# First version of a hand-synchronised five-engine kernel: group norm, dynamic 3x3 convolution and residual, then group norm, grouped 3x3 convolution and residual, pipelined over 32 images

A Trainium2 kernel in raw Bass, reviewed for correctness before it was run.

## The reference

~~~python
import numpy as np
import jax
import jax.numpy as jnp
def _softmax(x, axis=-1):
    return jax.nn.softmax(x, axis=axis)
def _gelu(x):
    return jax.nn.gelu(x, approximate=True)
def _silu(x):
    return jax.nn.silu(x)
def _sigmoid(x):
    return jax.nn.sigmoid(x)
def _layernorm(x, axis=-1, eps=1e-5):
    m = jnp.mean(x, axis=axis, keepdims=True)
    v = jnp.var(x, axis=axis, keepdims=True)
    return (x - m) / jnp.sqrt(v + eps)
def _scatter_add(tgt, idx, src, axis=0):
    return tgt.at[idx].add(src)
def _segment_sum(src, seg, n):
    return jax.ops.segment_sum(src, seg, n)
kernel_name = 'mk_conv_preact_d2_conv_nchw512_6dc32e'
def setup_inputs(seed: int = 0):
    np.random.seed(seed)
    _w = jnp.asarray
    def _rec_inputs():
        import jax
        import jax.numpy as jnp
        _gk = jax.random.key(seed)
        x = -9.26e-05 + 0.9999 * jax.random.normal(jax.random.fold_in(_gk, 1), (32, 512, 48, 48), jnp.float32)
        return x
    x = _rec_inputs()
    def _L0_conv_setup():
        import jax, jax.numpy as jnp
        import numpy as np
        K = 3
        M = 4
        key = jax.random.key(seed)
        ks = jax.random.split(key, 10)
        N, C, H, W = (32, 512, 48, 48)
        Cm = C // M
        P = 512
        sc = 0.05
        x = jax.random.normal(ks[0], (N, C, H, W), jnp.float32)
        Wc = jax.random.normal(ks[1], (Cm, C), jnp.float32) * sc
        bc = jax.random.normal(ks[2], (Cm,), jnp.float32) * sc
        Wkk = jax.random.normal(ks[3], (K * K,), jnp.float32) * sc
        bkk = jax.random.normal(ks[4], (K * K,), jnp.float32) * sc
        Wck = jax.random.normal(ks[5], (Cm, 2), jnp.float32) * sc
        bck = jax.random.normal(ks[6], (Cm,), jnp.float32) * sc
        b_ad = jax.random.normal(ks[7], (Cm,), jnp.float32) * sc
        Wf = jax.random.normal(ks[8], (P, Cm), jnp.float32) * sc
        bf = jax.random.normal(ks[9], (P,), jnp.float32) * sc
        return {'x': x, 'Wc': Wc, 'bc': bc, 'Wkk': Wkk, 'bkk': bkk, 'Wck': Wck, 'bck': bck, 'b_ad': b_ad, 'Wf': Wf, 'bf': bf}
    _L0_conv_all = _L0_conv_setup()
    _L0_conv_in = {k: v for k, v in _L0_conv_all.items() if k in ('Wc', 'bc', 'Wkk', 'bkk', 'Wck', 'bck', 'b_ad', 'Wf', 'bf', )}
    del _L0_conv_all
    def _L1_conv_setup():
        import jax, jax.numpy as jnp
        import numpy as np
        key = jax.random.key(seed)
        k1, k2 = jax.random.split(key)
        B, Cin, Cout, K, H, W = (32, 16, 16, 3, 256, 256)
        x = jax.random.normal(k1, (1, B * Cin, H, W), dtype=jnp.float32)
        kernels = jax.random.normal(k2, (B * Cout, Cin, K, K), dtype=jnp.float32)
        return {'x': x, 'kernels': kernels, 'batch_size': B}
    _L1_conv_all = _L1_conv_setup()
    _L1_conv_in = {k: v for k, v in _L1_conv_all.items() if k in ('kernels', )}
    del _L1_conv_all
    return {
        "x": x,
        "L0_conv_Wc": _L0_conv_in["Wc"],
        "L0_conv_bc": _L0_conv_in["bc"],
        "L0_conv_Wkk": _L0_conv_in["Wkk"],
        "L0_conv_bkk": _L0_conv_in["bkk"],
        "L0_conv_Wck": _L0_conv_in["Wck"],
        "L0_conv_bck": _L0_conv_in["bck"],
        "L0_conv_b_ad": _L0_conv_in["b_ad"],
        "L0_conv_Wf": _L0_conv_in["Wf"],
        "L0_conv_bf": _L0_conv_in["bf"],
        "L1_conv_kernels": _L1_conv_in["kernels"],
    }
def reference(x, L0_conv_Wc, L0_conv_bc, L0_conv_Wkk, L0_conv_bkk, L0_conv_Wck, L0_conv_bck, L0_conv_b_ad, L0_conv_Wf, L0_conv_bf, L1_conv_kernels):
    import jax
    import jax.numpy as jnp
    def _L0_conv_ref(x, Wc, bc, Wkk, bkk, Wck, bck, b_ad, Wf, bf):
        import jax, jax.numpy as jnp
        import numpy as np
        K = 3
        M = 4
        N, C, H, W = x.shape
        Cm = Wc.shape[0]
        k = K
        pad = (k - 1) // 2
        f = jax.nn.relu(jnp.einsum('oc,nchw->nohw', Wc, x) + bc[None, :, None, None])
        gk1 = jax.nn.relu(jnp.mean(x, axis=(2, 3)) @ Wc.T + bc)
        g_kern = (gk1[:, :, None] * Wkk[None, None, :] + bkk[None, None, :]).reshape(N, Cm, k, k)
        xm = x.reshape(N, C, k, H // k, k, W // k).max(axis=(3, 5))
        sk = jax.nn.relu(jnp.einsum('oc,nckl->nokl', Wc, xm) + bc[None, :, None, None])
        gs = jnp.stack([g_kern, sk], axis=2)
        dynW = jax.nn.relu(jnp.einsum('oj,ncjkl->nockl', Wck, gs) + bck[None, :, None, None, None])
        def conv_one(fn, wn):
            return jax.lax.conv_general_dilated(fn[None], wn, window_strides=(1, 1), padding=[(pad, pad), (pad, pad)])[0]
        y = jax.vmap(conv_one)(f, dynW) + b_ad[None, :, None, None]
        out = jnp.einsum('oc,nchw->nohw', Wf, y) + bf[None, :, None, None]
        return out
    def _L1_conv_ref(x, kernels, batch_size):
        import jax, jax.numpy as jnp
        import numpy as np
        return jax.lax.conv_general_dilated(x, kernels, window_strides=(1, 1), padding='SAME', dimension_numbers=('NCHW', 'OIHW', 'NCHW'), feature_group_count=batch_size)
    def _gn(v, G=32, eps=1e-5):
        B_, C_, H_, W_ = v.shape
        g = v.reshape(B_, G, C_ // G, H_, W_)
        m = jnp.mean(g, axis=(2, 3, 4), keepdims=True)
        s = jnp.var(g, axis=(2, 3, 4), keepdims=True)
        return ((g - m) / jnp.sqrt(s + eps)).reshape(v.shape)
    def _ln_c(v, eps=1e-6):
        m = jnp.mean(v, axis=1, keepdims=True)
        s = jnp.var(v, axis=1, keepdims=True)
        return (v - m) / jnp.sqrt(s + eps)
    def _ln_t(v, eps=1e-5):
        m = jnp.mean(v, axis=-1, keepdims=True)
        s = jnp.var(v, axis=-1, keepdims=True)
        return (v - m) / jnp.sqrt(s + eps)
    def _to_tokens(v):
        B_, C_, H_, W_ = v.shape
        return v.reshape(B_, C_, H_ * W_).transpose(0, 2, 1)
    def _from_tokens(t, like):
        B_, C_, H_, W_ = like.shape
        return t.transpose(0, 2, 1).reshape(B_, C_, H_, W_)
    x = x + _L0_conv_ref(_gn(x), L0_conv_Wc, L0_conv_bc, L0_conv_Wkk, L0_conv_bkk, L0_conv_Wck, L0_conv_bck, L0_conv_b_ad, L0_conv_Wf, L0_conv_bf)
    x = x + _L1_conv_ref(_gn(x), L1_conv_kernels, 32)
    return x
_drawn_inputs = setup_inputs
def setup_inputs(seed=0):
    import zlib
    import numpy as np
    out = dict(_drawn_inputs(seed))
    spreads = {}
    factors = {'L0_conv_bc': 8.0,
     'L0_conv_Wkk': 64.0,
     'L0_conv_bkk': 27.782,
     'L0_conv_b_ad': 44.279,
     'L0_conv_bf': 24.515}
    for name, (base, spread) in spreads.items():
        noise = np.random.default_rng([zlib.crc32(name.encode()), seed]).standard_normal(out[name].shape)
        drawn = base * np.exp(spread * noise) if base else spread * noise
        out[name] = jnp.asarray(drawn.astype(out[name].dtype))
    for name, factor in factors.items():
        out[name] = (out[name] * factor).astype(out[name].dtype)
    return out
~~~

## The kernel

A first version; none has passed the check yet.

The kernel runs both layers for each image. It overlaps the grouped convolution of image n-1 with the 1x1, dynamic 3x3 and 1x1 chain of image n. Matmul operands are split into high and low parts (float32r for the first layer, scaled fp16 for the second) to stay near fp32 accuracy. The intermediate image passes through DRAM, so that eight input rows by sixteen channels fill the 128 partitions and each band yields six output rows. All ordering is explicit: semaphores count monotonically and every per-image wait target is computed from the image index.

~~~python
from contextlib import ExitStack
import concourse.bass as bass
from concourse import mybir
F32 = mybir.dt.float32
F32R = mybir.dt.float32r
F16 = mybir.dt.float16
ALU = mybir.AluOpType
ACT = mybir.ActivationFunctionType
AX = mybir.AxisListType
P = 128
N, C, H, W = 32, 512, 48, 48
Q = C // P
PX = H * W
CM = 128
TAPS = 9
GC = 16
GQ = P // GC
G = C // GC
OR_ = 6
IR = OR_ + 2
NB = H // OR_
M6 = OR_ * GC
BW = NB * W
SLOTS = H + 2
TILES = [(0, 10), (10, 10), (20, 10), (30, 10), (40, 8)]
NT = len(TILES)
MAXW = 480
UNITS = NT * Q
EPS = 1e-5
XSCALE = 256.0
WSCALE = 8192.0
XS_RING, HL_RING, U_RING = 3, 4, 2
C_BANKS = 3
EARLY = 3
PX_BLOCK = 16
def row_parts(r0, rows):
    out, r = [], r0
    while r < r0 + rows:
        e = min(r0 + rows, (r // OR_ + 1) * OR_)
        out.append((r, e - r))
        r = e
    return out
PARTS = [row_parts(r0, rows) for r0, rows in TILES]
PART_SUM = [sum(len(p) for p in PARTS[:t]) for t in range(NT + 1)]
X1_OPS = Q * PART_SUM[NT]
def x1_count(t, c):
    return Q * PART_SUM[t] + (c + 1) * len(PARTS[t])
def partition_of(p):
    return GC * {0: 6, 7: 7}.get(p, p - 1)
T_SLOT = [0, 1, 2, 0]
def build(nc, x, wct, bc, wkk, bkk, wck, bck, b_ad, wft, bf, kt, out):
    x_d = x.rearrange("n (q p) h w -> n p q (h w)", q=Q)
    scratch = nc.dram_tensor("x1_rows", (N, C, SLOTS, W), F32, kind="Internal").ap()
    sc_w = scratch.rearrange("n (q p) s w -> n p q (s w)", q=Q)
    sc_r = scratch.rearrange("n (q j c) s w -> n q c j (s w)", q=Q, c=GC)
    with ExitStack() as ctx:
        def sb(name, shape, dt=F32):
            return ctx.enter_context(nc.sbuf_tensor(name, shape, dt))
        def bank(name):
            return ctx.enter_context(nc.psum_tensor(name, [P, 512], F32))
        def sem(name):
            return ctx.enter_context(nc.semaphore(name))
        xb = sb("xb", [P, Q, PX])
        x1b = sb("x1b", [P, Q, OR_, NB, W])
        mrow = sb("mrow", [P, Q, W])
        tb = sb("tb", [P, 3, GQ, NB, W])
        fh = sb("fh", [P, H + 2, W + 2], F32R)
        fl = sb("fl", [P, H + 2, W + 2], F32R)
        k_h = sb("k_h", [P, G, 3, M6], F16)
        k_l = sb("k_l", [P, G, 3, M6], F16)
        xs = sb("xs", [P, XS_RING, 2, MAXW], F32R)
        yp = sb("yp", [P, 2, 2, MAXW], F32R)
        hl = sb("hl", [P, HL_RING, 2, NB, W + 2], F16)
        un = sb("un", [P, U_RING, NB, W])
        dynh = sb("dynh", [P, TAPS, CM], F32R)
        dynl = sb("dynl", [P, TAPS, CM], F32R)
        dtmp = sb("dtmp", [P, TAPS, CM])
        wc = sb("wc", [P, Q, CM])
        wch = sb("wch", [P, Q, CM], F32R)
        wcl = sb("wcl", [P, Q, CM], F32R)
        wfh = sb("wfh", [P, C], F32R)
        wfl = sb("wfl", [P, C], F32R)
        rows = sb("rows", [P, 3, CM])
        ind = sb("ind", [P, GQ, GC])
        ones = sb("ones", [P, P])
        bmat = sb("bmat", [P, CM], F32R)
        onesr = sb("onesr", [P, W], F32R)
        ind8 = sb("ind8", [P, GQ])
        bcc = sb("bcc", [P, 1])
        badc = sb("badc", [P, 1])
        bfc = sb("bfc", [P, Q])
        kk9 = sb("kk9", [P, 2, TAPS])
        eps = sb("eps", [P, 2])
        kout = sb("kout", [P, 4])
        bst = sb("bst", [P, Q, NT, 6])
        mv = sb("mv", [P, Q, 2])
        cent = sb("cent", [P, Q, TAPS + 1])
        mx = sb("mx", [P, Q, TAPS])
        negm = sb("negm", [P, Q])
        va = sb("va", [P, 6, Q])
        ggs = sb("ggs", [P, TAPS + 1])
        gk = sb("gk", [P, TAPS])
        sums = sb("sums", [P, Q, PART_SUM[NT]])
        nmean = sb("nmean", [P, Q])
        m2 = sb("m2", [P, Q])
        vb = sb("vb", [P, 3, Q])
        spread = sb("spread", [P, 2, Q, GQ])
        vt = sb("vt", [P, 5, G])
        s_t = sb("s_t", [P, G])
        b_t = sb("b_t", [P, G])
        pac = [bank(f"pac{i}") for i in range(C_BANKS)]
        pb = [bank(f"pb{i}") for i in range(2)]
        pd = [bank(f"pd{i}") for i in range(2)]
        ps = bank("ps")
        const_in = sem("const_in")
        kt_in = sem("kt_in")
        x_in = [sem(f"x_in{c}") for c in range(Q)]
        t_in = [sem(f"t_in{c}") for c in range(Q)]
        x1_out = sem("x1_out")
        stored = [sem(f"stored{c}") for c in range(Q)]
        pool_const = sem("pool_const")
        kmax_all = sem("kmax_all")
        kmax_part = sem("kmax_part")
        vec_const = sem("vec_const")
        dve_const = sem("dve_const")
        dve_prep = sem("dve_prep")
        dve_dyn = sem("dve_dyn")
        dve_stat = sem("dve_stat")
        prep_done = sem("prep_done")
        stat_ready = sem("stat_ready")
        stat_mm = sem("stat_mm")
        stat_mm2 = sem("stat_mm2")
        stat_ready2 = sem("stat_ready2")
        sd_done = sem("sd_done")
        sd2_done = sem("sd2_done")
        negm_done = sem("negm_done")
        wc_done = sem("wc_done")
        dyn_done = sem("dyn_done")
        st_done = sem("st_done")
        mrow_done = sem("mrow_done")
        nmean_done = sem("nmean_done")
        xs_hi = sem("xs_hi")
        xs_lo = sem("xs_lo")
        a_mm = sem("a_mm")
        f_hi = sem("f_hi")
        f_lo = sem("f_lo")
        b_mm = sem("b_mm")
        y_hi = sem("y_hi")
        y_lo = sem("y_lo")
        c_mm = sem("c_mm")
        x1_done = sem("x1_done")
        sq_done = sem("sq_done")
        u_done = sem("u_done")
        hl_hi = sem("hl_hi")
        hl_lo = sem("hl_lo")
        d_mm = sem("d_mm")
        out_done = sem("out_done")
        def f32(ap):
            return ap.bitcast(F32)
        wcs = dtmp[:, 0:Q, :]
        stage = tb[:, :, :, :, :].rearrange("p a j b w -> p (a j b w)").rearrange("p (g m) -> p g m", m=M6)
        stage_flat = tb[:, :, :, :, :].rearrange("p a j b w -> p (a j b w)")
        kh_flat = k_h[:, :, :, :].rearrange("p g t m -> p (g t m)")
        kl_flat = k_l[:, :, :, :].rearrange("p g t m -> p (g t m)")
        def t_slot(c):
            return tb[:, T_SLOT[c], :, :, :]
        def reached(eng, semaphore, value):
            if not isinstance(value, int) or value > 0:
                eng.wait_ge(semaphore, value)
        def images(eng, step):
            step(0, d=False)
            step(1)
            with eng.Fori(2, N - 1) as n:
                step(n)
            step(N - 1, more=False)
        block = ctx.enter_context(nc.Block())
        @block.sync
        def _(sp):
            def load_x(n):
                reached(sp, x1_done, n * X1_OPS)
                for c in range(Q):
                    sp.dma_start(xb[:, c, :], x_d[n, :, c, :]).then_inc(x_in[c], 16)
            def write_x1(n):
                sp.wait_ge(x1_done, (n + 1) * X1_OPS)
                sp.wait_ge(mrow_done, n + 1)
                dst = sc_w[n]
                src = x1b[:, :, :, :, :].rearrange("p q k b w -> p q (k b w)")
                sp.dma_start(dst[:, :, 0:BW], src[:, :, 0:BW]).then_inc(x1_out, 16)
                sp.dma_start(dst[:, :, BW:BW + W], mrow[:, :, :]).then_inc(x1_out, 16)
                sp.dma_start(dst[:, :, BW + W:5 * BW + W], src[:, :, BW:5 * BW]).then_inc(x1_out, 16)
                sp.dma_start(dst[:, :, 5 * BW + W:5 * BW + 2 * W], mrow[:, :, :]).then_inc(x1_out, 16)
                sp.dma_start(dst[:, :, 5 * BW + 2 * W:], src[:, :, 5 * BW:]).then_inc(x1_out, 16)
            def load_t(n, c):
                if c == 0:
                    sp.wait_ge(x1_out, (n + 1) * 80)
                if c == 3:
                    sp.wait_ge(stored[0], (n + 1) * 16)
                else:
                    reached(sp, stored[3 if c == 0 else c], n * 16)
                for p in range(IR):
                    at = {0: 5 * BW + W, 1: 0, 7: W}.get(p, (p - 1) * BW + W)
                    k = partition_of(p)
                    sp.dma_start(t_slot(c)[k:k + GC].rearrange("c j b w -> c j (b w)"),
                                 sc_r[n, c, :, :, at:at + BW]).then_inc(t_in[c], 16)
            def store(n, c):
                sp.wait_ge(out_done, n * G + (c + 1) * GQ)
                sp.dma_start(out[n, c], t_slot(c)[0:M6].rearrange("p j b w -> p (j b w)")).then_inc(stored[c], 16)
            def d_first(n):
                for c in range(3):
                    load_t(n, c)
                store(n, 0)
                load_t(n, 3)
            def step(n, d=True, more=True):
                if d:
                    d_first(n - 1)
                if more:
                    load_x(n + 1)
                write_x1(n)
                if d:
                    for c in range(1, Q):
                        store(n - 1, c)
            load_x(0)
            for dst, src in ((wc[:, :, :], wct), (dtmp[:, 0:4, :].rearrange("p a b -> p (a b)"), wft),
                             (rows[:, 0, :], wck[0].partition_broadcast(P)), (rows[:, 1, :], wck[1].partition_broadcast(P)),
                             (rows[:, 2, :], bck.partition_broadcast(P)), (kk9[:, 0, :], wkk.partition_broadcast(P)),
                             (kk9[:, 1, :], bkk.partition_broadcast(P)), (bcc[:, :], bc.rearrange("(p a) -> p a", a=1)),
                             (badc[:, :], b_ad.rearrange("(p a) -> p a", a=1)), (bfc[:, :], bf),
                             (dtmp[0:1, Q, :], bc.rearrange("(a p) -> a p", a=1)),
                             (dtmp[32:33, Q, :], bc.rearrange("(a p) -> a p", a=1))):
                sp.dma_start(dst, src).then_inc(const_in, 16)
            sp.wait_ge(vec_const, 1)
            for p in range(IR):
                lo, hi = max(0, p - 2), min(OR_ - 1, p)
                k, at = partition_of(p), 2 - p + lo
                sp.dma_start(stage[k:k + GC, :, lo * GC:(hi + 1) * GC],
                             kt[:, :, at * GC:(at + hi - lo + 1) * GC]).then_inc(kt_in, 16)
            sp.wait_ge(vec_const, 3)
            images(sp, step)
            d_first(N - 1)
            for c in range(1, Q):
                store(N - 1, c)
            for c in range(Q):
                sp.wait_ge(stored[c], N * 16)
        @block.gpsimd
        def _(pool):
            pool.memset(ind[:, :, :], 1.0 / GC).then_inc(pool_const, 1)
            pool.memset(ind8[:, :], 1.0).then_inc(pool_const, 1)
            pool.wait_ge(pool_const, 2)
            for n, (base, mult, step_) in enumerate(((0, 1, -GC), (GC - 1, -1, GC))):
                pool.affine_select(out=ind[:, :, :], in_=ind[:, :, :], compare_op=ALU.is_ge, fill=0.0, base=base,
                                   pattern=[[step_, GQ], [0, GC]], channel_multiplier=mult).then_inc(pool_const, 1)
                pool.affine_select(out=ind8[:, :], in_=ind8[:, :], compare_op=ALU.is_ge, fill=0.0, base=base,
                                   pattern=[[step_, GQ]], channel_multiplier=mult).then_inc(pool_const, 1)
                pool.wait_ge(pool_const, 4 + 2 * n)
            pool.wait_ge(kmax_part, 1)
            pool.partition_all_reduce(kout[:, 1:2], kout[:, 0:1], P, bass.bass_isa.ReduceOp.max).then_inc(kmax_all, 1)
            def d_groups(n, groups):
                for g in groups:
                    pool.wait_ge(hl_hi, n * G + g + 1)
                    pool.tensor_tensor(hl[:, g % HL_RING, 1, :, 1:W + 1], un[:, g % U_RING], hl[:, g % HL_RING, 0, :, 1:W + 1],
                                       ALU.subtract).then_inc(hl_lo, 1)
            def step(n, d=True, more=True):
                if d:
                    d_groups(n - 1, range(G))
            images(pool, step)
            d_groups(N - 1, range(G))
        @block.scalar
        def _(act):
            def d_groups(n, groups):
                for g in groups:
                    if g % GQ == 0:
                        act.wait_ge(t_in[g // GQ], (n + 1) * 16 * IR)
                    if g == 0:
                        act.wait_ge(st_done, n + 1)
                    reached(act, hl_lo, n * G + g - U_RING + 1)
                    act.activation(un[:, g % U_RING], t_slot(g // GQ)[:, g % GQ], ACT.Identity,
                                   bias=b_t[:, g:g + 1], scale=s_t[:, g:g + 1]).then_inc(u_done, 1)
                    act.wait_ge(u_done, n * G + g + 1)
                    reached(act, d_mm, n * G + g - HL_RING + 1)
                    act.activation(hl[:, g % HL_RING, 0, :, 1:W + 1], un[:, g % U_RING], ACT.Copy).then_inc(hl_hi, 1)
            def f_high(n, t):
                r0, nr = TILES[t]
                act.wait_ge(a_mm, n * UNITS + Q * (t + 1))
                if t == 0:
                    reached(act, b_mm, n * NT)
                act.activation(fh[:, r0 + 1:r0 + 1 + nr, 1:W + 1], pac[t % 2][:, 0:nr * W].rearrange("p (r w) -> p r w", w=W),
                               ACT.Relu).then_inc(f_hi, 1)
            def a_phase(n, d):
                for t, (r0, nr) in enumerate(TILES):
                    for c in range(Q):
                        i = t * Q + c
                        if i == 0:
                            act.wait_ge(negm_done, n + 1)
                            reached(act, sq_done, n * Q)
                        reached(act, a_mm, n * UNITS + i - XS_RING + 1)
                        act.activation(xs[:, i % XS_RING, 0, 0:nr * W], xb[:, c, r0 * W:(r0 + nr) * W], ACT.Identity,
                                       bias=negm[:, c:c + 1]).then_inc(xs_hi, 1)
                    if t:
                        f_high(n, t - 1)
                    if d and t == 2:
                        root_second(n - 1)
                if d:
                    d_groups(n - 1, range(EARLY))
                f_high(n, NT - 1)
            def y_high(n, t):
                nr = TILES[t][1]
                act.wait_ge(b_mm, n * NT + t + 1)
                reached(act, c_mm, n * UNITS + Q * (t - 1) if t >= 2 else n * UNITS)
                act.activation(yp[:, t % 2, 0, 0:nr * W], pb[t % 2][:, 0:nr * W], ACT.Identity,
                               bias=badc[:, 0:1]).then_inc(y_hi, 1)
            def square(n, c):
                if c == 0:
                    act.wait_ge(nmean_done, n + 1)
                reached(act, sq_done, n * Q + c)
                act.activation(xs[:, :, :, :].rearrange("p a b m -> p (a b m)")[:, 0:PX], x1b[:, c].rearrange("p k b w -> p (k b w)"),
                               ACT.Square, bias=nmean[:, c:c + 1], accum_out=m2[:, c:c + 1]).then_inc(sq_done, 1)
            def root_first(n):
                act.wait_ge(stat_mm, 3 * n + 2)
                act.activation(va[:, 3, :], ps[:, 8:8 + Q], ACT.Sqrt, bias=eps[:, 0:1]).then_inc(sd_done, 1)
            def root_second(n):
                act.wait_ge(stat_mm2, 2 * n + 2)
                act.activation(vt[:, 0, :], ps[:, 96:96 + G], ACT.Sqrt, bias=eps[:, 1:2],
                               scale=XSCALE ** -2).then_inc(sd2_done, 1)
            def step(n, d=True, more=True):
                a_phase(n, d)
                if d:
                    d_groups(n - 1, range(EARLY, GQ))
                for t in range(NT - 1):
                    y_high(n, t)
                if d:
                    d_groups(n - 1, range(GQ, GQ + EARLY))
                y_high(n, NT - 1)
                at = GQ + EARLY
                for c in range(Q):
                    if d:
                        d_groups(n - 1, range(at, at + 3))
                        at += 3
                    square(n, c)
                if d:
                    d_groups(n - 1, range(at, G))
                if more:
                    root_first(n + 1)
            act.wait_ge(vec_const, 3)
            root_first(0)
            images(act, step)
            root_second(N - 1)
            d_groups(N - 1, range(G))
        @block.vector
        def _(vec):
            def chain(semaphore, n, per_image):
                count = [0]
                def go(ins):
                    count[0] += 1
                    assert count[0] <= per_image
                    ins.then_inc(semaphore, 1)
                    vec.wait_ge(semaphore, n * per_image + count[0])
                return go
            def constants():
                go = chain(dve_const, 0, 8)
                vec.memset(f32(fh[:, :, :]), 0.0)
                vec.memset(f32(fl[:, :, :]), 0.0)
                vec.memset(hl[:, :, :, :, :], 0.0)
                vec.memset(f32(onesr[:, :]), 1.0)
                vec.memset(ones[:, :], 1.0 / GC)
                vec.memset(f32(bmat[:, :]), 0.0)
                vec.memset(eps[:, 0:1], EPS)
                vec.memset(eps[:, 1:2], EPS / XSCALE ** 2)
                vec.memset(stage, 0.0).then_inc(vec_const, 1)
                vec.wait_ge(vec_const, 1)
                vec.wait_ge(const_in, 12 * 16)
                wf32 = dtmp[:, 0:4, :].rearrange("p a b -> p (a b)")
                vec.tensor_copy(bmat[0:1, :], dtmp[0:1, Q, :])
                vec.tensor_copy(bmat[32:33, :], dtmp[32:33, Q, :])
                go(vec.tensor_copy(wfh[:, :], wf32))
                vec.tensor_tensor(wfl[:, :], wf32, f32(wfh[:, :]), ALU.subtract)
                go(vec.tensor_tensor(dtmp[32:33, Q + 1, :], dtmp[32:33, Q, :], f32(bmat[32:33, :]), ALU.subtract))
                go(vec.tensor_copy(bmat[32:33, :], dtmp[32:33, Q + 1, :]))
                vec.wait_ge(kt_in, IR * 16)
                vec.tensor_reduce(kout[:, 0:1], stage_flat, AX.X, ALU.max, apply_absolute_value=True).then_inc(kmax_part, 1)
                vec.wait_ge(kmax_all, 1)
                go(vec.tensor_scalar(kout[:, 3:4], kout[:, 1:2], 1e-30, 1.0 / WSCALE, ALU.max, ALU.mult))
                go(vec.reciprocal(kout[:, 0:1], kout[:, 3:4]))
                go(vec.tensor_scalar(kout[:, 2:3], kout[:, 3:4], 1.0 / XSCALE, None, ALU.mult))
                go(vec.tensor_scalar(kh_flat, stage_flat, kout[:, 0:1], None, ALU.mult))
                vec.scalar_tensor_tensor(out=kl_flat, in0=stage_flat, scalar=kout[:, 0:1], in1=kh_flat,
                                         op0=ALU.mult, op1=ALU.subtract).then_inc(vec_const, 2)
            def inverse_root(out_, sd, half_v, go):
                go(vec.reciprocal(out_, sd))
                go(vec.tensor_tensor(sd, out_, out_, ALU.mult))
                go(vec.tensor_tensor(sd, sd, half_v, ALU.mult))
                return vec.scalar_tensor_tensor(out=out_, in0=sd, scalar=1.5, in1=out_, op0=ALU.add, op1=ALU.mult)
            def prep_pieces(n):
                def stats(c, t):
                    r0, nr = TILES[t]
                    if t == 0:
                        vec.wait_ge(x_in[c], (n + 1) * 16)
                    ins = vec.bn_stats(bst[:, c, t, :], xb[:, c, r0 * W:(r0 + nr) * W])
                    if t == NT - 1:
                        ins.then_inc(prep_done, 1)
                def maxima(c):
                    src = xb[:, c, :].rearrange("p (k r l w) -> p k l r w", k=3, r=PX_BLOCK, l=3)
                    for k in range(3):
                        ins = vec.tensor_reduce(mx[:, c, 3 * k:3 * k + 3], src[:, k], AX.XY, ALU.max)
                    ins.then_inc(prep_done, 1)
                pieces = []
                for c in range(Q):
                    pieces += [(stats, (c, t)) for t in range(NT)] + [(maxima, (c,))]
                return pieces
            def prep_end(n):
                go = chain(dve_prep, n, 13)
                vec.wait_ge(prep_done, 2 * Q * (n + 1))
                for c in range(Q):
                    ins = vec.bn_aggr(mv[:, c, :], bst[:, c].rearrange("p t s -> p (t s)"))
                ins.then_inc(stat_ready, 1)
                vec.wait_ge(stat_mm, 3 * n + 1)
                vec.tensor_scalar(negm[:, :], ps[:, 0:Q], -1.0, None, ALU.mult).then_inc(negm_done, 1)
                vec.wait_ge(negm_done, n + 1)
                go(vec.tensor_tensor(va[:, 0, :], mv[:, :, 0], negm[:, :], ALU.add))
                go(vec.tensor_tensor(va[:, 1, :], va[:, 0, :], va[:, 0, :], ALU.mult))
                vec.tensor_tensor(va[:, 2, :], va[:, 1, :], mv[:, :, 1], ALU.add).then_inc(stat_ready, 1)
                for c in range(Q):
                    vec.tensor_scalar(cent[:, c, 0:TAPS], mx[:, c, :], negm[:, c:c + 1], None, ALU.add)
                vec.tensor_copy(cent[:, :, TAPS], va[:, 0, :])
                vec.wait_ge(sd_done, n + 1)
                go(vec.tensor_scalar(va[:, 4, :], ps[:, 8:8 + Q], EPS, -0.5, ALU.add, ALU.mult))
                go(inverse_root(va[:, 5, :], va[:, 3, :], va[:, 4, :], go))
                for c in range(Q):
                    ins = vec.tensor_scalar(wcs[:, c, :], wc[:, c, :], va[:, 5, c:c + 1], None, ALU.mult)
                ins.then_inc(stat_ready, 1)
                vec.wait_ge(stat_ready, 3 * (n + 1))
                go(vec.tensor_copy(wch[:, :, :], wcs[:, :, :]))
                vec.tensor_tensor(wcl[:, :, :], wcs[:, :, :], f32(wch[:, :, :]), ALU.subtract).then_inc(wc_done, 1)
            def dynamic_kernel(n):
                go = chain(dve_dyn, n, 5)
                vec.wait_ge(stat_mm, 3 * n + 3)
                go(vec.tensor_scalar(ggs[:, :], ps[:, 16:16 + TAPS + 1], bcc[:, 0:1], 0.0, ALU.add, ALU.max))
                go(vec.scalar_tensor_tensor(out=gk[:, :], in0=kk9[:, 0, :], scalar=ggs[:, TAPS:TAPS + 1], in1=kk9[:, 1, :],
                                            op0=ALU.mult, op1=ALU.add))
                for k in range(TAPS):
                    ins = vec.scalar_tensor_tensor(out=dtmp[:, k, :], in0=rows[:, 1, :], scalar=ggs[:, k:k + 1], in1=rows[:, 2, :],
                                                   op0=ALU.mult, op1=ALU.add)
                go(ins)
                for k in range(TAPS):
                    ins = vec.scalar_tensor_tensor(out=dtmp[:, k, :], in0=rows[:, 0, :], scalar=gk[:, k:k + 1], in1=dtmp[:, k, :],
                                                   op0=ALU.mult, op1=ALU.add)
                go(ins)
                go(vec.tensor_scalar(dynh[:, :, :], dtmp[:, :, :], 0.0, None, ALU.max))
                vec.scalar_tensor_tensor(out=dynl[:, :, :], in0=dtmp[:, :, :], scalar=0.0, in1=f32(dynh[:, :, :]),
                                         op0=ALU.max, op1=ALU.subtract).then_inc(dyn_done, 1)
            def x1_means(n):
                vec.wait_ge(x1_done, (n + 1) * X1_OPS)
                vec.tensor_reduce(vb[:, 0, :], sums[:, :, :], AX.X, ALU.add).then_inc(dve_stat, 1)
                vec.wait_ge(dve_stat, 11 * n + 1)
                vec.tensor_scalar(nmean[:, :], vb[:, 0, :], -1.0 / PX, None, ALU.mult).then_inc(nmean_done, 1)
            def x1_group_means(n):
                vec.wait_ge(stat_mm2, 2 * n + 1)
                reached(vec, x1_out, n * 80)
                vec.tensor_scalar(mrow[:, :, :], ps[:, 32:32 + Q].unsqueeze(2).to_broadcast([P, Q, W]), -1.0, None,
                                  ALU.mult).then_inc(mrow_done, 1)
                vec.tensor_tensor(vb[:, 1, :], ps[:, 32:32 + Q], nmean[:, :], ALU.subtract).then_inc(dve_stat, 1)
                vec.wait_ge(dve_stat, 11 * n + 2)
                vec.tensor_tensor(vb[:, 2, :], vb[:, 1, :], vb[:, 1, :], ALU.mult).then_inc(dve_stat, 1)
            def x1_variances(n):
                vec.wait_ge(sq_done, (n + 1) * Q)
                vec.wait_ge(dve_stat, 11 * n + 3)
                vec.scalar_tensor_tensor(out=vb[:, 0, :], in0=m2[:, :], scalar=1.0 / PX, in1=vb[:, 2, :],
                                         op0=ALU.mult, op1=ALU.add).then_inc(dve_stat, 1)
                vec.wait_ge(dve_stat, 11 * n + 4)
                mask = ind8[:, :].unsqueeze(1).to_broadcast([P, Q, GQ])
                vec.tensor_tensor(spread[:, 0], nmean[:, :].unsqueeze(2).to_broadcast([P, Q, GQ]), mask, ALU.mult)
                vec.tensor_tensor(spread[:, 1], vb[:, 0, :].unsqueeze(2).to_broadcast([P, Q, GQ]), mask,
                                  ALU.mult).then_inc(stat_ready2, 1)
            def x1_scales(n):
                vec.wait_ge(sd2_done, n + 1)
                vec.tensor_scalar(vt[:, 1, :], ps[:, 96:96 + G], -0.5 * XSCALE ** -2, -0.5 * EPS * XSCALE ** -2, ALU.mult,
                                  ALU.add).then_inc(dve_stat, 1)
                vec.wait_ge(dve_stat, 11 * n + 5)
                at = [5]
                def go(ins):
                    at[0] += 1
                    ins.then_inc(dve_stat, 1)
                    vec.wait_ge(dve_stat, 11 * n + at[0])
                reached(vec, u_done, n * G)
                go(inverse_root(s_t[:, :], vt[:, 0, :], vt[:, 1, :], go))
                vec.tensor_tensor(b_t[:, :], ps[:, 64:64 + G], s_t[:, :], ALU.mult).then_inc(st_done, 1)
                assert at[0] == 9
            def x_low(n, i):
                t, c = divmod(i, Q)
                r0, nr = TILES[t]
                vec.wait_ge(xs_hi, n * UNITS + i + 1)
                vec.scalar_tensor_tensor(out=xs[:, i % XS_RING, 1, 0:nr * W], in0=xb[:, c, r0 * W:(r0 + nr) * W],
                                         scalar=negm[:, c:c + 1], in1=f32(xs[:, i % XS_RING, 0, 0:nr * W]),
                                         op0=ALU.add, op1=ALU.subtract).then_inc(xs_lo, 1)
            def f_low(n, t):
                r0, nr = TILES[t]
                vec.wait_ge(f_hi, n * NT + t + 1)
                vec.scalar_tensor_tensor(out=fl[:, r0 + 1:r0 + 1 + nr, 1:W + 1],
                                         in0=pac[t % 2][:, 0:nr * W].rearrange("p (r w) -> p r w", w=W), scalar=0.0,
                                         in1=f32(fh[:, r0 + 1:r0 + 1 + nr, 1:W + 1]), op0=ALU.max,
                                         op1=ALU.subtract).then_inc(f_lo, 1)
            def y_low(n, t):
                nr = TILES[t][1]
                vec.wait_ge(y_hi, n * NT + t + 1)
                vec.scalar_tensor_tensor(out=yp[:, t % 2, 1, 0:nr * W], in0=pb[t % 2][:, 0:nr * W], scalar=badc[:, 0:1],
                                         in1=f32(yp[:, t % 2, 0, 0:nr * W]), op0=ALU.add,
                                         op1=ALU.subtract).then_inc(y_lo, 1)
            def residual(n, t):
                if t == 0:
                    reached(vec, x1_out, n * 80)
                for c in range(Q):
                    vec.wait_ge(c_mm, n * UNITS + t * Q + c + 1)
                    acc = pac[(t * Q + c) % C_BANKS]
                    r0 = TILES[t][0]
                    for j, (r, m) in enumerate(PARTS[t]):
                        k, b = r % OR_, r // OR_
                        vec.scalar_tensor_tensor(
                            out=x1b[:, c, k:k + m, b, :], in0=acc[:, (r - r0) * W:(r - r0 + m) * W].rearrange("p (r w) -> p r w", w=W),
                            scalar=bfc[:, c:c + 1], in1=xb[:, c, r * W:(r + m) * W].rearrange("p (r w) -> p r w", w=W),
                            op0=ALU.add, op1=ALU.add,
                            accum_out=sums[:, c, PART_SUM[t] + j:PART_SUM[t] + j + 1]).then_inc(x1_done, 1)
            def output(n, g):
                vec.wait_ge(d_mm, n * G + g + 1)
                dst = t_slot(g // GQ)[0:M6, g % GQ]
                vec.scalar_tensor_tensor(out=dst, in0=pd[g % 2][0:M6, 0:BW].rearrange("p (b w) -> p b w", w=W),
                                         scalar=kout[0:M6, 2:3], in1=dst, op0=ALU.mult, op1=ALU.add).then_inc(out_done, 1)
            def step(n, d=True, more=True):
                for t in range(NT):
                    for c in range(Q):
                        x_low(n, t * Q + c)
                    if t:
                        f_low(n, t - 1)
                    if d and t == 0:
                        x1_variances(n - 1)
                    if d and t == 2:
                        x1_scales(n - 1)
                f_low(n, NT - 1)
                dynamic_kernel(n)
                if d:
                    for g in range(GQ):
                        output(n - 1, g)
                y_low(n, 0)
                for t in range(1, NT):
                    y_low(n, t)
                    residual(n, t - 1)
                residual(n, NT - 1)
                x1_means(n)
                pieces = prep_pieces(n + 1) if more else []
                if not d:
                    x1_group_means(n)
                for g in range(GQ, G) if d else ():
                    output(n - 1, g)
                    if g == GQ + EARLY:
                        x1_group_means(n)
                    if g >= GQ + 4:
                        for what, args in pieces[:(2 if g % 4 == 0 else 1)]:
                            what(*args)
                        pieces = pieces[(2 if g % 4 == 0 else 1):]
                for what, args in pieces:
                    what(*args)
                if more:
                    prep_end(n + 1)
            constants()
            vec.wait_ge(pool_const, 6)
            for what, args in prep_pieces(0):
                what(*args)
            prep_end(0)
            images(vec, step)
            x1_variances(N - 1)
            x1_scales(N - 1)
            for g in range(G):
                output(N - 1, g)
        @block.tensor
        def _(pe):
            def three(acc, high_w, low_w, high_x, low_x, start, stop):
                pe.matmul(acc, high_w, high_x, start=start, stop=False)
                pe.matmul(acc, high_w, low_x, start=False, stop=False)
                return pe.matmul(acc, low_w, high_x, start=False, stop=stop)
            def a_tile(n, t):
                nr = TILES[t][1]
                if t >= 2:
                    pe.wait_ge(f_lo, n * NT + t - 1)
                acc = pac[t % 2][:, 0:nr * W]
                pe.matmul(acc.rearrange("p (r w) -> p r w", w=W), bmat[:, :], onesr[:, :].unsqueeze(1).to_broadcast([P, nr, W]),
                          start=True, stop=False)
                for c in range(Q):
                    i = t * Q + c
                    pe.wait_ge(xs_lo, n * UNITS + i + 1)
                    three(acc, wch[:, c, :], wcl[:, c, :], xs[:, i % XS_RING, 0, 0:nr * W], xs[:, i % XS_RING, 1, 0:nr * W],
                          False, c == Q - 1).then_inc(a_mm, 1)
            def b_tile(n, t):
                r0, nr = TILES[t]
                pe.wait_ge(f_lo, n * NT + min(t + 2, NT))
                reached(pe, y_lo, n * NT + t - 1 if t >= 2 else n * NT)
                acc = pb[t % 2][:, 0:nr * W].rearrange("p (r w) -> p r w", w=W)
                for k in range(TAPS):
                    dy, dx = divmod(k, 3)
                    ins = three(acc, dynh[:, k, :], dynl[:, k, :], fh[:, r0 + dy:r0 + dy + nr, dx:dx + W],
                                fl[:, r0 + dy:r0 + dy + nr, dx:dx + W], k == 0, k == TAPS - 1)
                ins.then_inc(b_mm, 1)
            def c_tile(n, t):
                nr = TILES[t][1]
                pe.wait_ge(y_lo, n * NT + t + 1)
                for c in range(Q):
                    i = t * Q + c
                    if i >= C_BANKS:
                        j = i - C_BANKS
                        pe.wait_ge(x1_done, n * X1_OPS + x1_count(j // Q, j % Q))
                    three(pac[i % C_BANKS][:, 0:nr * W], wfh[:, c * P:(c + 1) * P], wfl[:, c * P:(c + 1) * P],
                          yp[:, t % 2, 0, 0:nr * W], yp[:, t % 2, 1, 0:nr * W], True, True).then_inc(c_mm, 1)
            def d_group(n, g):
                pe.wait_ge(hl_lo, n * G + g + 1)
                reached(pe, out_done, n * G + g - 1)
                acc = pd[g % 2][0:M6, 0:BW].rearrange("p (b w) -> p b w", w=W)
                s = g % HL_RING
                for dx in range(3):
                    ins = three(acc, k_h[:, g, dx, :], k_l[:, g, dx, :], hl[:, s, 0, :, dx:dx + W], hl[:, s, 1, :, dx:dx + W],
                                dx == 0, dx == 2)
                ins.then_inc(d_mm, 1)
            def group_sums(n):
                pe.wait_ge(stat_ready, 3 * n + 1)
                pe.matmul(ps[:, 0:Q], ind_m, mv[:, :, 0], start=True, stop=True).then_inc(stat_mm, 1)
                pe.wait_ge(stat_ready, 3 * n + 2)
                pe.matmul(ps[:, 8:8 + Q], ind_m, va[:, 2, :], start=True, stop=True).then_inc(stat_mm, 1)
            def kernel_inputs(n):
                pe.wait_ge(stat_ready, 3 * n + 3)
                for c in range(Q):
                    ins = pe.matmul(ps[:, 16:16 + TAPS + 1], wcs[:, c, :], cent[:, c, :], start=c == 0, stop=c == Q - 1)
                ins.then_inc(stat_mm, 1)
            def x1_group_means(n):
                pe.wait_ge(nmean_done, n + 1)
                pe.matmul(ps[:, 32:32 + Q], ind_m, nmean[:, :], start=True, stop=True).then_inc(stat_mm2, 1)
            def x1_spread(n):
                pe.wait_ge(stat_ready2, n + 1)
                pe.matmul(ps[:, 64:64 + 2 * G], ones[:, :], spread[:, :, :, :].rearrange("p a q j -> p (a q j)"),
                          start=True, stop=True).then_inc(stat_mm2, 1)
            def step(n, d=True, more=True):
                pe.wait_ge(wc_done, n + 1)
                reached(pe, x1_done, n * X1_OPS)
                for t in range(NT):
                    a_tile(n, t)
                    if d and t == 1:
                        x1_spread(n - 1)
                kernel_inputs(n)
                if d:
                    for g in range(GQ):
                        d_group(n - 1, g)
                pe.wait_ge(dyn_done, n + 1)
                b_tile(n, 0)
                for t in range(1, NT):
                    b_tile(n, t)
                    c_tile(n, t - 1)
                c_tile(n, NT - 1)
                if not d:
                    x1_group_means(n)
                for g in range(GQ, G) if d else ():
                    d_group(n - 1, g)
                    if g == GQ + 2:
                        x1_group_means(n)
                if more:
                    group_sums(n + 1)
            ind_m = ind[:, :, :].rearrange("p j c -> p (j c)")
            pe.wait_ge(pool_const, 6)
            pe.wait_ge(vec_const, 3)
            group_sums(0)
            images(pe, step)
            x1_spread(N - 1)
            for g in range(G):
                d_group(N - 1, g)
INPUTS = ["x", "wct", "bc", "wkk", "bkk", "wck", "bck", "b_ad", "wft", "bf", "kt"]
def kernel(x, L0_conv_Wc, L0_conv_bc, L0_conv_Wkk, L0_conv_bkk, L0_conv_Wck, L0_conv_bck, L0_conv_b_ad, L0_conv_Wf,
           L0_conv_bf, L1_conv_kernels):
    import numpy as np
    from concourse import bacc
    from concourse.bass_utils import run_bass_kernel_spmd
    laid_out = {
        "x": np.asarray(x),
        "wct": np.asarray(L0_conv_Wc).reshape(CM, Q, P).transpose(2, 1, 0),
        "bc": np.asarray(L0_conv_bc),
        "wkk": np.asarray(L0_conv_Wkk),
        "bkk": np.asarray(L0_conv_bkk),
        "wck": np.asarray(L0_conv_Wck).T,
        "bck": np.asarray(L0_conv_bck),
        "b_ad": np.asarray(L0_conv_b_ad),
        "wft": np.asarray(L0_conv_Wf).T,
        "bf": np.asarray(L0_conv_bf).reshape(Q, P).T,
        "kt": np.asarray(L1_conv_kernels).reshape(G, GC, GC, 3, 3).transpose(2, 0, 4, 3, 1)[:, :, :, ::-1, :].reshape(GC, G * 3, 3 * GC),
    }
    nc = bacc.Bacc("TRN2", target_bir_lowering=False, num_devices=1, dynamic_dma_scratch_size=1024)
    arrays, aps = {}, {}
    for name in INPUTS:
        a = np.ascontiguousarray(laid_out[name])
        arrays[name] = a
        aps[name] = nc.dram_tensor(name, a.shape, mybir.dt.from_np(a.dtype), kind="ExternalInput").ap()
    out = nc.dram_tensor("out", (N, Q, M6, GQ * BW), F32, kind="ExternalOutput").ap()
    build(nc, *[aps[name] for name in INPUTS], out)
    r = run_bass_kernel_spmd(nc, [arrays], core_ids=[0])
    got = r.results[0]["out"].reshape(N, Q, OR_, GC, GQ, NB, W)
    return np.ascontiguousarray(got.transpose(0, 1, 4, 3, 5, 2, 6)).reshape(N, C, H, W)
~~~

## The check

The check is the build for the chip, then a run in the instruction-level simulator with its race detector on. The run must end, and the outputs must be finite and agree with the reference within bounds. The ways it can end:

A. it passes
B. a data race: two accesses to the same memory (SBUF, PSUM or DRAM) that nothing orders, a PSUM bank conflict among them
C. a semaphore race: a wait that different increments can meet, or an increment or clear that is not ordered with a wait and can change what the wait sees
D. deadlock or hang: instructions wait on each other for ever, whether the build finds the cycle, the simulator stops, or the run times out
E. NaN or inf turns up in an output or on the way
F. wrong values: finite, but they differ from the reference by more than the check allows
G. a read of memory that was never written or still holds another tile's data, or an access out of bounds
H. the build refuses the kernel: no space, an operand or instruction that the hardware rules do not allow, or a check of the builder such as low-precision accumulation
I. the chip stops the program with an error

## The review, before the run

**Space.** The SBUF tensors sum to about 226.8 kB per partition. That fits under 224 KiB less the 1 KiB DMA scratch, with little to spare. PSUM uses 3+2+2+1 = 8 banks.

**PSUM reuse, safe.**
- `pac` in the A phase: `a_tile` waits `f_lo` for tile t-2.
- `pac` in the C phase: units from the fourth on wait `x1_done` through `x1_count`. The first three are covered by `dyn_done`, which follows the last `f_low`.
- `pb` waits on `y_lo`.
- `ps` is shared by PE, ACT and DVE. `x1_spread(n-1)` follows `wc_done`. `kernel_inputs(n)` follows `a_tile(n,3)`, whose `xs_lo` wait comes after both `root_second` and `x1_scales`. `group_sums(n+1)` follows the DVE reads of columns 32 to 35.

**SBUF reuse, safe.**
- `xs` is covered by `a_mm`, and its use as scratch in `square` by `nmean_done` and `sq_done`.
- `yp` is covered by `c_mm`, and `fh` by `b_mm`.
- `xb` is covered by `x1_done`.
- `x1b` is covered by `x1_out` and `sq_done`.
- The alias `wcs` on `dtmp` is covered by `stat_mm`.

**DMA counts, safe.** `const_in` 12*16, `kt_in` 8*16, `x1_out` 80 per image and `t_in` 128 per image all match, and every wait asks for the full total.

**DVE self-waits, where the count fails.** `chain` waits for `n * per_image + count[0]`. That target is reachable only if every earlier image made exactly `per_image` increments. The guard `assert count[0] <= per_image` accepts fewer.
- `dynamic_kernel` declares 5 and makes 5: `ggs`, `gk`, two `go(ins)` and `dynh`. It is right.
- `constants` declares 8 and makes 7. This is harmless, because it runs once with n = 0.
- `prep_end` declares 13 in `go = chain(dve_prep, n, 13)`. Its calls are `va[:, 0]`, `va[:, 1]`, `va[:, 4]`, three inside `inverse_root`, the outer `go` on its result, and `wch`. That makes 8, and nothing else increments `dve_prep`.

`prep_end(0)` therefore leaves `dve_prep` at 8. At the end of `step(0)`, `prep_end(1)` issues its first `go`. The semaphore becomes 9 and VectorE waits for 1*13 + 1 = 14. The only engine that could raise it is the one waiting.

The other engines then stop:
- PE finishes the first matmul of `group_sums(1)` and waits for `stat_ready` 5, which stays at 4.
- ACT waits in `root_first(1)` for `stat_mm` 5.
- GpSimd waits for `hl_hi`.
- SP waits in `store(0, 0)` for `out_done`.

`dve_stat` has the same defect. Its waits use `11 * n`, but an image makes 1 + 2 + 1 + 5 = 9 increments, and `assert at[0] == 9` confirms the last number. `x1_means(1)` would wait for 12 with the semaphore at 10. The waits cannot simply be dropped: the Trainium skill's VectorE page says a same-engine read-after-write is not safe without one. The strides must become 8 and 9.

**Layout, a second fault behind the first.** `write_x1` places row class k=5 at `dst[:, :, 5 * BW + 2 * W:]`, after the second `mrow`. `load_t` maps p=6, which is that class, through the default `(p - 1) * BW + W`, giving 5*BW + W. That is the same offset as p=0, so band b receives row 6b-1 in place of 6b+5. One row in six would be wrong as convolution input and as residual. The run never reaches the comparison.

**Numerics.** The Newton step, the fp16 scales (256 and 8192), the flipped `kt` bands and the variance split are all correct.

**Other doubts.** The builder might refuse float32r operands zeroed through an fp32 view, or `then_inc(vec_const, 2)`. No race or unwritten read appeared in image 0, the only image that completes its first layer.

The place that deserves least trust is the stride passed to `chain` in `prep_end`.

A 1%, B 3%, C 1%, D 86%, E 0%, F 3%, G 1%, H 5%, I 0%.

Forecast: D

## The result

The version deadlocked.

~~~text
DeadlockException: Deadlock detected!
simulate(): machine quiescent with 34 timeline(s) still parked — deadlock:
  core 0 I-116: parked on SemWait { wait: SyncWait { sync_type: semaphore, id: 151, ant_name: Some("out_done"), wait_mode: sem_ge_imm, wait_value: Some(8), wait_reg: None }, receive_overhead_ns: 0 }
  core 0 I-2284: parked on SemWait { wait: SyncWait { sync_type: semaphore, id: 120, ant_name: Some("dve_prep"), wait_mode: sem_ge_imm, wait_value: Some(14), wait_reg: None }, receive_overhead_ns: 7 }
  core 0 I-2286: parked on DeviceAcquire { device: Engine { engine: DVE, component: WAIT_STAGE }, role: OTHER, parts: DeviceParts { mask: 65535, mode: 0 } }
  core 0 I-2287: parked on DeviceAcquire { device: Engine { engine: DVE, component: WAIT_STAGE }, role: OTHER, parts: DeviceParts { mask: 65535, mode: 0 } }
  core 0 I-2288: parked on DeviceAcquire { device: Engine { engine: DVE, component: WAIT_STAGE }, role: OTHER, parts: DeviceParts { mask: 65535, mode: 0 } }
  core 0 I-2289: parked on DeviceAcquire { device: Engine { engine: DVE, component: WAIT_STAGE }, role: OTHER, parts: DeviceParts { mask: 65535, mode: 0 } }
  core 0 I-2290: parked on DeviceAcquire { device: Engine { engine: DVE, component: WAIT_STAGE }, role: OTHER, parts: DeviceParts { mask: 65535, mode: 0 } }
  core 0 I-2291: parked on DeviceAcquire { device: Engine { engine: DVE, component: WAIT_STAGE }, role: OTHER, parts: DeviceParts { mask: 65535, mode: 0 } }
  core 0 I-2293: parked on DeviceAcquire { device: Engine { engine: DVE, component: WAIT_STAGE }, role: OTHER, parts: DeviceParts { mask: 65535, mode: 0 } }
  core 0 I-2295: parked on DeviceAcquire { device: Engine { engine: DVE, component: WAIT_STAGE }, role: OTHER, parts: DeviceParts { mask: 65535, mode: 0 } }
  core 0 I-2303: parked on DeviceAcquire { device: Engine { engine: DVE, component: ISSUE_QUEUE }, role: OTHER, parts: DeviceParts { mask: 65535, mode: 0 } }
  core 0 I-3807: parked on DeviceAcquire { device: Engine { engine: PE, component: WAIT_STAGE }, role: OTHER, parts: DeviceParts { mask: 65535, mode: 0 } }
  core 0 I-3807: parked on SemWait { wait: SyncWait { sync_type: semaphore, id: 124, ant_name: Some("stat_ready"), wait_mode: sem_ge_imm, wait_value: Some(5), wait_reg: None }, receive_overhead_ns: 29 }
  core 0 I-3809: parked on DeviceAcquire { device: Engine { engine: PE, component: WAIT_STAGE }, role: OTHER, parts: DeviceParts { mask: 65535, mode: 0 } }
  core 0 I-509: parked on SemWait { wait: SyncWait { sync_type: semaphore, id: 148, ant
~~~

## The repair

A later version passed the same check. Against the failing version:

~~~diff
--- before.py
+++ after.py
@@ -198,7 +198,7 @@
                 else:
                     reached(sp, stored[3 if c == 0 else c], n * 16)
                 for p in range(IR):
-                    at = {0: 5 * BW + W, 1: 0, 7: W}.get(p, (p - 1) * BW + W)
+                    at = {0: 5 * BW + W, 1: 0, 6: 5 * BW + 2 * W, 7: W}.get(p, (p - 1) * BW + W)
                     k = partition_of(p)
                     sp.dma_start(t_slot(c)[k:k + GC].rearrange("c j b w -> c j (b w)"),
                                  sc_r[n, c, :, :, at:at + BW]).then_inc(t_in[c], 16)
@@ -407,8 +407,9 @@
                     pieces += [(stats, (c, t)) for t in range(NT)] + [(maxima, (c,))]
                 return pieces
             def prep_end(n):
-                go = chain(dve_prep, n, 13)
+                go = chain(dve_prep, n, 8)
                 vec.wait_ge(prep_done, 2 * Q * (n + 1))
+                vec.tensor_copy(cent[:, :, 0:TAPS], mx[:, :, :])
                 for c in range(Q):
                     ins = vec.bn_aggr(mv[:, c, :], bst[:, c].rearrange("p t s -> p (t s)"))
                 ins.then_inc(stat_ready, 1)
@@ -419,7 +420,7 @@
                 go(vec.tensor_tensor(va[:, 1, :], va[:, 0, :], va[:, 0, :], ALU.mult))
                 vec.tensor_tensor(va[:, 2, :], va[:, 1, :], mv[:, :, 1], ALU.add).then_inc(stat_ready, 1)
                 for c in range(Q):
-                    vec.tensor_scalar(cent[:, c, 0:TAPS], mx[:, c, :], negm[:, c:c + 1], None, ALU.add)
+                    vec.tensor_scalar(cent[:, c, 0:TAPS], cent[:, c, 0:TAPS], negm[:, c:c + 1], None, ALU.add)
                 vec.tensor_copy(cent[:, :, TAPS], va[:, 0, :])
                 vec.wait_ge(sd_done, n + 1)
                 go(vec.tensor_scalar(va[:, 4, :], ps[:, 8:8 + Q], EPS, -0.5, ALU.add, ALU.mult))
@@ -447,10 +448,11 @@
                 go(vec.tensor_scalar(dynh[:, :, :], dtmp[:, :, :], 0.0, None, ALU.max))
                 vec.scalar_tensor_tensor(out=dynl[:, :, :], in0=dtmp[:, :, :], scalar=0.0, in1=f32(dynh[:, :, :]),
                                          op0=ALU.max, op1=ALU.subtract).then_inc(dyn_done, 1)
+            STAT_LINKS = 9
             def x1_means(n):
                 vec.wait_ge(x1_done, (n + 1) * X1_OPS)
                 vec.tensor_reduce(vb[:, 0, :], sums[:, :, :], AX.X, ALU.add).then_inc(dve_stat, 1)
-                vec.wait_ge(dve_stat, 11 * n + 1)
+                vec.wait_ge(dve_stat, STAT_LINKS * n + 1)
                 vec.tensor_scalar(nmean[:, :], vb[:, 0, :], -1.0 / PX, None, ALU.mult).then_inc(nmean_done, 1)
             def x1_group_means(n):
                 vec.wait_ge(stat_mm2, 2 * n + 1)
@@ -458,14 +460,14 @@
                 vec.tensor_scalar(mrow[:, :, :], ps[:, 32:32 + Q].unsqueeze(2).to_broadcast([P, Q, W]), -1.0, None,
                                   ALU.mult).then_inc(mrow_done, 1)
                 vec.tensor_tensor(vb[:, 1, :], ps[:, 32:32 + Q], nmean[:, :], ALU.subtract).then_inc(dve_stat, 1)
-                vec.wait_ge(dve_stat, 11 * n + 2)
+                vec.wait_ge(dve_stat, STAT_LINKS * n + 2)
                 vec.tensor_tensor(vb[:, 2, :], vb[:, 1, :], vb[:, 1, :], ALU.mult).then_inc(dve_stat, 1)
             def x1_variances(n):
                 vec.wait_ge(sq_done, (n + 1) * Q)
-                vec.wait_ge(dve_stat, 11 * n + 3)
+                vec.wait_ge(dve_stat, STAT_LINKS * n + 3)
                 vec.scalar_tensor_tensor(out=vb[:, 0, :], in0=m2[:, :], scalar=1.0 / PX, in1=vb[:, 2, :],
                                          op0=ALU.mult, op1=ALU.add).then_inc(dve_stat, 1)
-                vec.wait_ge(dve_stat, 11 * n + 4)
+                vec.wait_ge(dve_stat, STAT_LINKS * n + 4)
                 mask = ind8[:, :].unsqueeze(1).to_broadcast([P, Q, GQ])
                 vec.tensor_tensor(spread[:, 0], nmean[:, :].unsqueeze(2).to_broadcast([P, Q, GQ]), mask, ALU.mult)
                 vec.tensor_tensor(spread[:, 1], vb[:, 0, :].unsqueeze(2).to_broadcast([P, Q, GQ]), mask,
@@ -474,16 +476,16 @@
                 vec.wait_ge(sd2_done, n + 1)
                 vec.tensor_scalar(vt[:, 1, :], ps[:, 96:96 + G], -0.5 * XSCALE ** -2, -0.5 * EPS * XSCALE ** -2, ALU.mult,
                                   ALU.add).then_inc(dve_stat, 1)
-                vec.wait_ge(dve_stat, 11 * n + 5)
+                vec.wait_ge(dve_stat, STAT_LINKS * n + 5)
                 at = [5]
                 def go(ins):
                     at[0] += 1
                     ins.then_inc(dve_stat, 1)
-                    vec.wait_ge(dve_stat, 11 * n + at[0])
+                    vec.wait_ge(dve_stat, STAT_LINKS * n + at[0])
                 reached(vec, u_done, n * G)
                 go(inverse_root(s_t[:, :], vt[:, 0, :], vt[:, 1, :], go))
                 vec.tensor_tensor(b_t[:, :], ps[:, 64:64 + G], s_t[:, :], ALU.mult).then_inc(st_done, 1)
-                assert at[0] == 9
+                assert at[0] == STAT_LINKS
             def x_low(n, i):
                 t, c = divmod(i, Q)
                 r0, nr = TILES[t]
~~~

## Which parts matter

Each of these was run through the same check:

- the repair without its part at lines 201 to 201 (from `at = {0: 5 * BW + W, 1: 0, 7: W}.get(p, (p - 1) * BW + W)`) of the failing version: gave wrong values ("output 0 (32, 512, 48, 48): relative error 1.512e-01 (under 2e-2 is asked for); farthest at (9, 285, 5, 3): -7.3965911865234375 for -106.47626495361328")
- only the part of the repair at lines 201 to 201 (from `at = {0: 5 * BW + W, 1: 0, 7: W}.get(p, (p - 1) * BW + W)`) of the failing version: deadlocked, as before
- only the part of the repair at lines 410 to 422 (from `go = chain(dve_prep, n, 13)`) of the failing version: deadlocked, as before
- only the part of the repair at lines 450 to 453 (from `def x1_means(n):`) of the failing version: deadlocked, as before
- the repair without its part at lines 410 to 422 (from `go = chain(dve_prep, n, 13)`) of the failing version: deadlocked, as before
- the repair without its part at lines 461 to 461 (from `vec.wait_ge(dve_stat, 11 * n + 2)`) of the failing version: deadlocked, as before

## Why

The fault is a per-image stride larger than the increments made per image, on two semaphores that VectorE both increments and waits on.

**First stop, `dve_prep`.** `chain` waits for `n * per_image + count[0]`, and `prep_end` passes 13 in `go = chain(dve_prep, n, 13)`. Its `go` calls are `va[:, 0]`, `va[:, 1]`, `va[:, 4]`, three inside `inverse_root`, one on its result, and `wch`, which makes 8. The guard `assert count[0] <= per_image` accepts 8.

With n = 0 the stride contributes nothing, so `prep_end(0)` completes and leaves the semaphore at 8. `prep_end(1)` runs at the end of VectorE's `step(0)`. Its first `go` raises the semaphore to 9 and waits for 1*13 + 1 = 14, the value in the message for `dve_prep`. Every further increment of `dve_prep` comes later in VectorE's own program, behind this wait.

The other engines are held by that one wait:
- PE has run the first matmul of `group_sums(1)` and waits for `stat_ready` 3*1 + 2 = 5. The fifth increment is on `va[:, 2, :]`, two instructions after the stuck `go`.
- By the code, ACT waits in `root_first(1)` for `stat_mm` 5, which PE's second matmul would give. The printed text is cut off before any such entry.
- The last printed entry names semaphore 148. Counting allocations back from `out_done` at 151, that is `hl_hi`, which GpSimd awaits.
- SP waits in `store(0, 0)` for `out_done` 8. VectorE's `output(0, g)` calls lie in `step(1)`, behind the stuck wait.

**Second stop, `dve_stat`.** The waits use `11 * n`, but an image makes 1 + 2 + 1 + 5 = 9 increments. `x1_means(1)` would raise the semaphore to 10 and wait for 12.

**What the runs of parts decide.** The `prep_end` part alone still deadlocks, and so does the repair without it. The repair without the line-461 change also deadlocks: in `x1_group_means(1)` the semaphore stands at 11 and the wait asks for 13. Everything except line 201 runs to the end, so the rest of the repair removes the hang; by the count it is the stride changes that do so. They cure it: each target equals the increments made, and every wait remains.

**Line 201 is a separate fault.** `write_x1` puts row class 5 at 5*BW + 2*W, while `load_t` read p = 6 at 5*BW + W, the offset of p = 0. Without the new entry the relative error is 1.512e-01. The farthest element is in row 5 (6*0 + 5), in the affected class. The passing version needs this line too, but it plays no part in the deadlock.

**Not settled.** The `cent` copy and the in-place `tensor_scalar` compute the same values as before and add no `dve_prep` increment. They share a part with the stride change and were not run apart from it, so whether the race detector needed them is not shown. Strides 8 and 9 plus line 201, without the `cent` edits, is the smallest candidate: not run. The messages of the partial deadlocks are not printed, so their stopping places above come from the count.

## On a chip

The hang would occur on a chip too, because by the code the only engine that can raise `dve_prep` is the one waiting on it; the Trainium skill's page on debugging hangs lists unsatisfiable semaphore waits as a cause, and the run would be expected to time out. By the code, the wrong offset for p = 6 would give wrong rows there as well.

## The review in hindsight

The forecast was right in letter and cause. The deciding step was to count the increments behind `go = chain(dve_prep, n, 13)`, three of them inside `inverse_root`, and to set 8 against 13. From that the review derived "The semaphore becomes 9 and VectorE waits for 1*13 + 1 = 14", which is the message's value. It also gave `stat_ready` 5 for PE and `store(0, 0)` on `out_done` for SP, both printed.

Two further findings were confirmed. The strides it asked for, 8 and 9, are those of the repair. The row offset it put behind the hang gives the wrong values seen when line 201 is left out.

Its doubts about a refusal by the builder did not come true, since the run reached the simulator. It found nothing against the direct read of `mx` into `cent`, which the repair changed. No run shows whether that change was needed, so it cannot be called a miss.

## What to carry to other kernels

When a wait target is written as image index times stride plus position, count the increments one image really makes, those inside helpers included, and require equality with the stride. A guard with `<=` lets a too-large stride through, and the first image hides it because the index is zero; work out the second image's first wait with numbers. Check every semaphore that uses the pattern, because curing one here still left a deadlock, by the count that of the other, and go on checking the data layout behind the hang.
